# A change to a kernel

A Trainium2 kernel in raw Bass. Each change is traced through the code before it is run; then its result is given, and at the end why.

## The inputs

From the reference program:

~~~python
kernel_name = 'mk_recurrent_d2_jaxref_r8_a1a90c'
~~~

The reference program's inputs, by name, type and shape:

~~~text
L0_attn_x: float32 [4, 1024, 128]
L0_attn_g1: float32 [128]
L0_attn_b1: float32 [128]
L0_attn_Wqkv_a: float32 [128, 384]
L0_attn_bqkv_a: float32 [384]
L0_attn_Wp_a: float32 [128, 128]
L0_attn_bp_a: float32 [128]
L0_attn_Wqkv_s: float32 [128, 384]
L0_attn_bqkv_s: float32 [384]
L0_attn_Wo_s: float32 [128, 128]
L0_attn_bo_s: float32 [128]
L0_attn_Wo: float32 [128, 128]
L0_attn_bo: float32 [128]
L0_attn_gm: float32 [128]
L0_attn_bm: float32 [128]
L0_attn_W1: float32 [128, 512]
L0_attn_b1m: float32 [512]
L0_attn_W2: float32 [512, 128]
L0_attn_b2m: float32 [128]
L0_ffn_W_fc: float32 [512, 128]
L0_ffn_ln_w: float32 [512]
L0_ffn_ln_b: float32 [512]
L0_ffn_W_proj: float32 [128, 512]
L1_attn_wq: float32 [1024, 128]
L1_attn_wk: float32 [1024, 128]
L1_attn_wv: float32 [1024, 128]
L1_attn_wo: float32 [128, 1024]
L1_ffn_w_gate: float32 [352, 128]
L1_ffn_w_up: float32 [352, 128]
L1_ffn_w_down: float32 [128, 352]
~~~

## The kernel

This version passes the check below. Parts that the changes do not touch are left out, as marked.

~~~python
from contextlib import ExitStack
import numpy as np
import concourse.bass as bass
from concourse import mybir
F32 = mybir.dt.float32
F32R = mybir.dt.float32r
BF16 = mybir.dt.bfloat16
I32 = mybir.dt.int32
ALU = mybir.AluOpType
ACT = mybir.ActivationFunctionType
X = mybir.AxisListType.X
NB, L, C = 4, 1024, 128
P = 128
T = L // P
H0, E0 = 16, 8
GR, GH = 4, 4
HH = 2 * GH
H1, E1 = 16, 64
FF, FB = 512, 4
FI = 352
QB = 16
# ... lines 22 to 24 left out
LN_EPS = 1e-5
# ... lines 26 to 32 left out
R_BV, R_BO, R_B2 = 0, 256, 384
R_N = 512
JOBS = (
    [("xaT", "a", 0), ("ks", "a", 1), ("qa", "a", 2), ("ka", "v", 3), ("qs", "a", 1), ("xnT", "v", 0),
     ("v0", "v", 2), ("v1", "v", 3), ("ktok", "a", 0), ("kv", "v", 1),
     ("den", "v", 2), ("inter", "a", 3),
     ("sumT", "a", 0), ("fT_0", "a", 1), ("mixed", "v", 2), ("fT_1", "a", 3), ("fT_2", "a", 0), ("fT_3", "a", 1),
# ... lines 40 to 50 left out
    def __init__(self, sem, per_seq, before=0):
        self.sem, self.per_seq, self.before = sem, per_seq, before
# ... lines 53 to 72 left out
def place_uses():
    size = [1 if name in range(4) else 2 for name in USES]
    last, first_bank = [-4, -3, -2, -1], []
    for u, n in enumerate(size):
        _, at = min((max(last[at:at + n]), at) for at in range(0, 4, n))
        first_bank.append(at)
        last[at:at + n] = [u] * n
    before = []
    last = [u - NU for u in last]
    for u, n in enumerate(size):
        at = first_bank[u]
        before.append(max(last[at:at + n]))
# ... lines 85 to 92 stand in the diff
            return ctx.enter_context(nc.sbuf_tensor(name, shape, dt))
        def sem(name):
            return ctx.enter_context(nc.semaphore(name))
        def sig(name, per_seq, before=0):
            return Signal(sem(name), per_seq, before)
# ... lines 98 to 100 left out
        row = sb("row", [P, R_N])
# ... lines 102 to 121 left out
        xs = sb("xs", [P, T, C])
        xn = sb("xn", [P, T, C])
        xa = sb("xa", [P, T, C])
        tmp = sb("tmp", [P, T, C])
        st = sb("st", [P, 8, T])
        hst = sb("hst", [P, 5, T])
        xnT = sb("xnT", [P, L])
        xaT = sb("xaT", [P, L])
        big = sb("big", [P, 8 * L])
        big0, big1 = big[:, 0:4 * L], big[:, 4 * L:8 * L]
# ... lines 132 to 135 left out
        NQ = T * FI
        work = sb("work", [P, 4 * NQ])
        kaT, qf, kf, z0, z1, z2, z3, interT, ktok_, state_ = (work[:, k * L:(k + 1) * L] for k in range(10))
        ktok, state = (w.rearrange("p (t c) -> p t c", t=T) for w in (ktok_, state_))
        qa_, qz_, qy_, qs_ = (work[:, k * NQ:(k + 1) * NQ] for k in range(4))
        val = sb("val", [P, T, 2 * C])
        rdenT = kaT
        winT = sb("winT", [P, L])
        linT = sb("linT", [P, L])
        sumT = sb("sumT", [P, L])
        x1 = sb("x1", [P, T, C])
        s0 = sb("s0", [P, T, C])
        gate = sb("gate", [P, T, C])
        xc = sumT[:, :].rearrange("p (t c) -> p t c", t=T)
        wnat = x1[:, 0:2 * 3, :].rearrange("p (k t) c -> p k t c", k=2)
        wdn = s0[:, :, :].rearrange("p t c -> p (t c)")[:, 0:FI]
# ... lines 152 to 157 left out
        den = sb("den", [P, 4, GH])
# ... lines 159 to 166 left out
        y_hi, y_lo, x_hi, x_lo = (sb(name, [P, L], F32R)[:, :] for name in ("y_hi", "y_lo", "x_hi", "x_lo"))
        Z = linT[:, :].rearrange("p (t c) -> p t c", t=T)
        pb = [probs[:, k * L:(k + 1) * L] for k in range(4)]
# ... lines 170 to 173 left out
        qfm = [w[:, :, :] for w in (x1, s0, gate)]
        vdiff = interT.rearrange("p (t c) -> p t c", t=T)
        qsc = sb("qsc", [P, 2, NQ // QB])
        hh = big0[:, 0:NQ].rearrange("p (t n) -> p t n", t=T)
        hq = big1[:, 0:NQ].rearrange("p (t n) -> p t n", t=T)
        sg = sb("sg", [P, 2, FI])
        hqT = big0[:, 0:3 * L].rearrange("p (k r) -> p k r", k=3)
# ... lines 181 to 185 left out
        def jflat(name):
            return flat(JOBS[JOB[name]][2])
        def jtiles(name):
            return tiles(JOBS[JOB[name]][2])
# ... lines 190 to 195 left out
        x_in = sig("x_in", 16)
# ... lines 197 to 200 left out
        by_v = sig("drained_by_vector", sum(e == "v" for _, e, _ in JOBS))
        by_a = sig("drained_by_scalar", sum(e == "a" for _, e, _ in JOBS))
        v_own = sem("v_own")
        stat_in = sig("stat_in", 5)
        rstd_out = sig("rstd_out", 5)
        xn_ready = sig("xn_ready", 5)
# ... lines 207 to 212 left out
        win_exp = sig("win_exp", 32)
        win_rden = sig("win_rden", 32)
        win_norm = sig("win_norm", 32)
        win_tr = sig("win_tr", 32)
# ... lines 217 to 222 stand in the diff
        win_out = sig("win_out", T)
        lin_a = sig("lin_a", 32)
        lin_am = sig("lin_am", 32)
        lin_pv = sig("lin_pv", 32)
        lin_out = sig("lin_out", T)
# ... lines 228 to 247 left out
        fsign = sig("fp4_sign", 2)
        fscale = sig("fp4_scale", 1)
# ... lines 250 to 255 left out
        def drained(eng, b, name):
            k = JOB[name]
            eng.wait_ge(*(by_v if JOBS[k][1] == "v" else by_a)(b, drained_count(k)))
        @block.sync
        def _(sp):
# ... lines 261 to 264 left out
            sp.dma_start(row[:, :], rtab.partition_broadcast(P)).then_inc(loaded, 16)
# ... lines 266 to 271 left out
            def load_x(b):
                sp.dma_start(xs[:, :, :], x[b].rearrange("(t p) c -> p t c", p=P)).then_inc(x_in.sem, 16)
            def sequence(b, last):
                sp.wait_ge(*xn_ready(b, 4))
                load_x(b if last else b + 1)
                with sp.Fori(0, H1) as h:
                    sp.wait_ge(t_full, b * (H1 * NT) + h * NT + (2 + T_IDX["B"] + 1))
# ... lines 279 to 284 left out
            with sp.Fori(0, NB - 1) as b:
# ... lines 286 to 288 left out
            sp.wait_ge(*x_in(NB, 16))
            sp.wait_ge(hw_in, 16 * (NB * H1 + 2))
        @block.gpsimd
        def _(pool):
# ... lines 293 to 297 left out
            def rstd(b, k, dst, src):
                pool.wait_ge(*stat_in(b, k + 1))
                pool.tensor_tensor(dst, src, mhalf[:, :], ALU.pow).then_inc(rstd_out.sem, 1)
            def first_norms(b):
                rstd(b, 0, st[:, 3, :], st[:, 2, :])
                rstd(b, 1, st[:, 5, :], st[:, 4, :])
            first_norms(0)
            with pool.Fori(0, NB) as b:
                steps = [0]
                def step(ins):
                    steps[0] += 1
                    ins.then_inc(p_own.sem, 1)
                def link(ins):
                    step(ins)
                    pool.wait_ge(*p_own(b, steps[0]))
# ... lines 313 to 318 stand in the diff
                        pool.wait_ge(*stored(b, 0))
                    if n >= 3:
                        pool.wait_ge(*lin_a(b, 4 * (n - 2)))
                    pool.tensor_tensor(qfm[n % 3], qf[:, n * P:(n + 1) * P].unsqueeze(1).broadcast_to([P, HH, P]),
                                       hmask.unsqueeze(2).broadcast_to([P, HH, P]), ALU.mult)\
                        .then_inc(qfm_ready.sem, 1)
                for s in range(4 * T):
# ... lines 326 to 329 left out
                    pool.tensor_tensor(p[:, :, :], p[:, :, :],
                                       rdn[:, s % 4, :].unsqueeze(2).broadcast_to([P, GH, P]),
# ... lines 332 to 335 left out
                for k in range(3, 5):
                    rstd(b, k, st[:, 3, :], st[:, 2, :])
                first_norms(b + 1)
                b3 = lambda ap: ap.rearrange("p (n q) -> p n q", q=QB)
                scale = lambda k: qsc[:, k, :].unsqueeze(2).broadcast_to([P, NQ // QB, QB])
                pool.wait_ge(*fsign(b, 2))
                pool.wait_ge(*fscale(b, 1))
# ... lines 343 to 345 left out
                def over(k):
                    mid, half_steps = midpoints[k]
                    step(pool.tensor_scalar(z[k % 2], qa_, mid, half_steps, ALU.is_gt, ALU.mult))
                link(pool.tensor_tensor(b3(qa_), b3(qa_), scale(1), ALU.mult))
                step(pool.tensor_tensor(b3(qs_), b3(qs_), scale(0), ALU.mult))
                step(pool.tensor_scalar(qy_, qa_, 0.25, None, ALU.is_gt))
                over(0)
                for k in range(len(midpoints)):
                    pool.wait_ge(*p_own(b, steps[0]))
                    step(pool.tensor_tensor(qy_, qy_, z[k % 2], ALU.add))
# ... lines 356 to 358 left out
                pool.tensor_tensor(hq_, qy_, qs_, ALU.mult).then_inc(hq_ready.sem, 1)
                assert steps[0] == p_own.per_seq, steps
        @block.scalar
        def _(act):
            act.wait_ge(loaded, 16 * 9)
            for dst, src in ((ident_b, C_ID), (causal_b, C_CAUS)):
                act.activation(dst[:, :], cst[:, src:src + P], ACT.Copy).then_inc(set_a, 1)
            for k in range(2):
                act.activation(qs_[:, k * 3 * P:(k + 1) * 3 * P], wnat[:, k, :, :].rearrange("p t c -> p (t c)"),
                               ACT.Sign).then_inc(set_a, 1)
            act.activation(qs_[:, 6 * P:6 * P + FI], wdn[:, :], ACT.Sign).then_inc(set_a, 1)
            act.wait_ge(set_v, 16)
            act.sem_inc(u_free, NU)
            with act.Fori(0, NB) as b:
# ... lines 373 to 375 left out
                act.activation(xaT[:, :], jflat("xaT"), ACT.Identity, bias=vec[:, V_B1:V_B1 + 1],
                               scale=vec[:, V_G1:V_G1 + 1]).then_inc(by_a.sem, 1)
                def features(job, neg_part, pos_part, bias, minus_bias, scale):
                    full(job)
                    act.activation(neg_part[:, :], jflat(job), ACT.Relu, bias=minus_bias, scale=-scale)\
                       .then_inc(feat_neg.sem, 1)
                    act.activation(pos_part[:, :], jflat(job), ACT.Relu, bias=bias, scale=scale).then_inc(by_a.sem, 1)
# ... lines 383 to 386 left out
                for j in range(HH):
                    ins = act.activation(qam[:, 0:T // 2, j, :], jtiles("qa")[:, 0:T // 2, :], ACT.Identity,
                                         bias=bqa_m[:, j:j + 1], scale=hmask_s[:, j:j + 1])
                ins.then_inc(by_a.sem, 1)
                features("qs", z0, z1, bqs_s[:, 0:1], bqs_neg[:, 0:1], WIN_SCALE)
                full("ktok")
                act.activation(ktok[:, :, :], jtiles("ktok"), ACT.Copy).then_inc(by_a.sem, 1)
# ... lines 394 to 399 left out
                for s in range(4 * T):
# ... lines 401 to 406 left out
                    for j in range(GH):
                        ins = act.activation(pr[s % 4][:, j, :], S[:, j, P:2 * P], ACT.Exp,
                                             bias=nmx[:, s % 4, j:j + 1], accum_out=den[:, s % 4, j:j + 1])
# ... lines 410 to 412 left out
                full("inter")
                act.activation(interT[:, P:L], jflat("inter")[:, P:L], ACT.Copy).then_inc(by_a.sem, 1)
# ... lines 415 to 423 left out
                def drain_fT(f):
                    full(f"fT_{f}")
                    act.activation(hidT[:, f, :], jflat(f"fT_{f}"), ACT.Identity,
# ... lines 427 to 429 left out
                act.activation(sumT[:, :], jflat("sumT"), ACT.Identity, bias=bsum[:, 0:1]).then_inc(by_a.sem, 1)
# ... lines 431 to 433 left out
                act.activation(gate[:, :, :], jtiles("ffn"), ACT.Silu).then_inc(by_a.sem, 1)
                full("hT")
                act.activation(xaT[:, :], jflat("hT"), ACT.Identity, bias=vec[:, V_BM:V_BM + 1],
                               scale=vec[:, V_GM:V_GM + 1]).then_inc(by_a.sem, 1)
                for f in range(FB):
                    full(f"w1_{f}")
                    act.activation(h1T[:, f, :], jflat(f"w1_{f}"), ACT.Gelu,
                                   bias=vec[:, V_B1M + f:V_B1M + f + 1]).then_inc(by_a.sem, 1)
                def gate_and_up():
                    for t in range(T):
                        full(f"gu_{t}")
                        if t >= 2:
                            act.wait_ge(*by_v(b, drained_count(JOB[f"gu_{t - 2}"])))
                        act.activation(sg[:, t % 2, :], jflat(f"gu_{t}")[:, 0:FI], ACT.Silu).then_inc(up_done.sem, 1)
                    act.wait_ge(*by_v(b, drained_count(JOB[f"gu_{T - 1}"])))
                    hidden = hh.rearrange("p t n -> p (t n)")
                    act.activation(qa_[:, :], hidden, ACT.Abs)
                    act.activation(qs_[:, :], hidden, ACT.Sign).then_inc(fsign.sem, 1)
                act.wait_ge(*xn_ready(b, 4))
                act.activation(qs_[:, 0:L], xn[:, :, :].rearrange("p t c -> p (t c)"), ACT.Sign)\
                   .then_inc(fsign.sem, 1)
                drained(act, b, "x1T")
                act.activation(x_hi, xnT[:, :], ACT.Copy).then_inc(x_hi_ready.sem, 1)
                def l1_head(i, first):
                    for u, use in enumerate(USES):
                        if use == "Y":
# ... lines 460 to 482 stand in the diff
                    act.activation(hqT[0:n, k, :], jflat(f"hqT_{k}")[0:n, :], ACT.Copy).then_inc(by_a.sem, 1)
                full("down")
                act.activation(gate[:, :, :], jtiles("down"), ACT.Silu).then_inc(by_a.sem, 1)
        @block.vector
        def _(dve):
            own = [0]
            def bc(ap, n):
                return ap.unsqueeze(2).broadcast_to([P, ap.shape[1], n])
            def bcm(ap, n):
                return ap.unsqueeze(1).broadcast_to([P, n, ap.shape[1]])
            def fp4(link, src, dst, sgn, nblk):
                a = qa_[:, 0:nblk * QB]
                z = qz_[:, 0:nblk * QB]
                y = qy_[:, 0:nblk * QB]
                sc, rs = qsc[:, 0, 0:nblk], qsc[:, 1, 0:nblk]
                b3 = lambda ap: ap.rearrange("p (n q) -> p n q", q=QB)
                link(dve.tensor_reduce(sc, b3(src), X, ALU.max, apply_absolute_value=True))
                link(dve.tensor_scalar(sc, sc, 1.0 / 6.0, 1e-12, ALU.mult, ALU.max))
                link(dve.reciprocal(rs, sc))
                link(dve.tensor_tensor(b3(y), b3(src), bc(rs, QB), ALU.mult))
                link(dve.scalar_tensor_tensor(a, y, -1.0, y, ALU.mult, ALU.max))
                link(dve.tensor_scalar(z, a, 5.0, 2.0, ALU.is_gt, ALU.mult))
                link(dve.scalar_tensor_tensor(y, a, 3.5, z, ALU.is_gt, ALU.add))
                link(dve.scalar_tensor_tensor(z, a, 2.5, y, ALU.is_gt, ALU.add))
                link(dve.tensor_scalar(y, z, 2.0, None, ALU.mult))
                link(dve.scalar_tensor_tensor(z, a, 1.75, y, ALU.is_gt, ALU.add))
                link(dve.scalar_tensor_tensor(y, a, 1.25, z, ALU.is_gt, ALU.add))
                link(dve.scalar_tensor_tensor(z, a, 0.75, y, ALU.is_gt, ALU.add))
                link(dve.scalar_tensor_tensor(y, a, 0.25, z, ALU.is_gt, ALU.add))
                link(dve.scalar_tensor_tensor(b3(z), b3(sgn), 0.5, bc(sc, QB), ALU.mult, ALU.mult))
                return dve.tensor_tensor(dst, y, z, ALU.mult)
            def slink(ins):
                own[0] += 1
                ins.then_inc(v_own, 1)
                dve.wait_ge(v_own, own[0])
            dve.wait_ge(loaded, 16 * 9)
            dve.wait_ge(pool_const, 4)
            for k, w in enumerate((W_FC, W_PROJ)):
                dve.tensor_reduce(rsum[:, k:k + 1], wts[:, w:w + FF], X, ALU.add, apply_absolute_value=True)\
                   .then_inc(set_v, 1)
            dve.wait_ge(set_pe, 1)
            slink(dve.tensor_scalar(half[:, 0:2], bank(0)[:, 0:2], 1.0 / (FF * C), 1e-6, ALU.mult, ALU.add))
            slink(dve.tensor_scalar(half[:, 2:4], half[:, 0:2], -0.5, None, ALU.mult))
            slink(dve.tensor_scalar(half[:, 0:2], half[:, 0:2], 0.5, None, ALU.mult))
            for k, w in enumerate((W_FC, W_PROJ)):
                m = wts[:, w:w + FF]
                slink(dve.tensor_scalar(qa_[:, 0:FF], m, half[:, 2 + k:3 + k], None, ALU.is_lt))
                slink(dve.scalar_tensor_tensor(qz_[:, 0:FF], m, half[:, k:k + 1], qa_[:, 0:FF], ALU.is_gt, ALU.subtract))
# ... lines 531 to 538 left out
            dve.tensor_tensor(bsum[:, :], vec[:, V_BPA:V_BPA + 1], vec[:, V_BOS:V_BOS + 1], ALU.add).then_inc(set_v, 1)
            dve.wait_ge(set_a, 5)
            for k in range(2):
                src = wnat[:, k, :, :].rearrange("p t c -> p (t c)")
                fp4(slink, src, src, qs_[:, k * 3 * P:(k + 1) * 3 * P], 3 * P // QB).then_inc(set_v, 1)
                dve.wait_ge(set_v, 17 + k)
            fp4(slink, wdn[:, :], wdn[:, :], qs_[:, 6 * P:6 * P + FI], FI // QB).then_inc(set_v, 1)
# ... lines 546 to 550 left out
                dve.tensor_copy(wdT[0:n, k, :], bank(2 + k)[0:n, 2 * P:3 * P]).then_inc(set_v, 1)
            dve.wait_ge(t_full, 1)
            dve.tensor_copy(G_hi[:, :], bank(4)[:, 0:P]).then_inc(g_hi_ready, 1)
            dve.wait_ge(g_hi_ready, 1)
            dve.tensor_tensor(G_lo[:, :], bank(4)[:, 0:P], G_hi[:, :], ALU.subtract).then_inc(t_free, 1)
# ... lines 556 to 573 stand in the diff
                dve.tensor_scalar(st[:, 4, :], st[:, 7, :], LN_EPS, None, ALU.add).then_inc(stat_in.sem, 1)
# ... lines 575 to 581 stand in the diff
                def link(ins):
                    own[0] += 1
                    ins.then_inc(v_own, 1)
                    dve.wait_ge(v_own, b * V_STEPS + (setup_steps + own[0]))
                def full(name):
                    dve.wait_ge(*filled(b, JOB[name] + 1))
                full("qa")
                for j in range(HH):
                    ins = dve.tensor_scalar(qam[:, T // 2:T, j, :], jtiles("qa")[:, T // 2:T, :],
                                            hmask_s[:, j:j + 1], bqa_m[:, j:j + 1], ALU.mult, ALU.add)
                ins.then_inc(masked_q.sem, 1)
                full("ka")
                dve.tensor_scalar(kaT[:, :], jflat("ka"), vec[:, V_BKA:V_BKA + 1], None, ALU.add)\
                   .then_inc(by_v.sem, 1)
                for k, (pos_part, ee, ff) in enumerate(((z3, z2, kf), (z1, z0, qf))):
                    if k:
                        full("xnT")
                        dve.tensor_copy(xnT[:, :], jflat("xnT")).then_inc(by_v.sem, 1)
                    dve.wait_ge(*feat_exp(b, k + 1))
                    dve.scalar_tensor_tensor(ff[:, :], ee[:, :], 0.0001, pos_part[:, :], ALU.add, ALU.add)\
                       .then_inc(feat.sem, 1)
                for k in range(2):
                    full(f"v{k}")
                    dve.tensor_tensor(val[:, 4 * k:4 * k + 4, :],
                                      jflat(f"v{k}").rearrange("p (t n) -> p t n", n=2 * C),
                                      bcm(row[:, R_BV:R_BV + 2 * C], 4), ALU.add).then_inc(by_v.sem, 1)
                full("kv")
                dve.tensor_tensor(tmp[:, 0:T - 1, :], jtiles("kv")[:, 0:T - 1, :],
                                  bcm(cst[:, C_BLK:C_BLK + P], T - 1), ALU.mult).then_inc(by_v.sem, 1)
                def beside_window(s):
                    if s == 1:
                        drained(dve, b, "kv")
                        link(dve.tensor_copy(state[:, 1, :], tmp[:, 0, :]))
                    if 2 <= s < T:
                        if s > 2:
                            dve.wait_ge(*state_step(b, s - 2))
                        dve.tensor_tensor(state[:, s, :], state[:, s - 1, :], tmp[:, s - 1, :], ALU.add)\
                           .then_inc(state_step.sem, 1)
                    if s == T:
                        dve.wait_ge(*feat(b, 2))
                        link(dve.tensor_tensor_scan(z0[:, :], kf[:, :], kf[:, :], 0.0, ALU.add, ALU.bypass))
# ... lines 623 to 626 left out
                def win_front(s):
                    n = s // 4
                    S = pair[s % 2][:, :, :].rearrange("p a n -> p (a n)").rearrange("p (j k) -> p j k", j=GH)
                    if s < 4:
                        scores_there(s)
                        own[0] += 1
                        dve.memset(poke[:, s:s + 1], 0.0).then_inc(v_own, 1)
                    before = S[:, :, 0:P] if n else bcm(neg[:, :], GH)
                    link(dve.copy_predicated(S[:, :, P:2 * P], bcm(cst[:, C_JGT:C_JGT + P].bitcast(I32), GH), before))
                    dve.tensor_reduce(nmx[:, s % 4, :], S[:, :, P:2 * P], X, ALU.max, negate=True)\
                       .then_inc(win_max.sem, 1)
                def win_recip(s):
                    dve.wait_ge(*win_exp(b, s + 1))
                    dve.reciprocal(rdn[:, s % 4, :], den[:, s % 4, :]).then_inc(win_rden.sem, 1)
                def win_mask(s):
# ... lines 642 to 646 left out
                    dve.tensor_tensor(ptc[s % 3][:, :, :], ptp[s % 3][:, :, :], bcm(cst[:, C_KLE:C_KLE + P], GH),
                                      ALU.mult).then_inc(win_pt.sem, 1)
                def pick(n):
                    link(dve.tensor_tensor(ext[:, :, :], bank(6 + n % 2).rearrange("p (j r) -> p j r", j=GH),
                                           bc(gmask, P), ALU.mult))
                    return ext[:, :, :].rearrange("p j r -> p r j")
                def win_extract(n):
                    dve.wait_ge(*win_pv(b, 4 * n + 4))
                    dve.tensor_reduce(winT[:, n * P:(n + 1) * P], pick(n), X, ALU.add).then_inc(win_out.sem, 1)
# ... lines 656 to 665 left out
                def lin_evac(s):
# ... lines 667 to 669 left out
                    dve.tensor_tensor(am[s % 3][:, :, :], bank(s % 4).rearrange("p (j r) -> p j r", j=GH),
                                      bcm(cst[:, C_KLE:C_KLE + P], GH), ALU.mult).then_inc(lin_am.sem, 1)
                def lin_extract(n):
                    at = slice(n * P, (n + 1) * P)
                    dve.wait_ge(*lin_pv(b, 4 * n + 4))
                    link(dve.tensor_reduce(red[:, :], pick(n), X, ALU.add))
                    src = red
                    if n:
                        link(dve.tensor_tensor(red2[:, :], red[:, :], interT[:, at], ALU.add))
# ... lines 679 to 691 stand in the diff
                        dve.wait_ge(*fc_gelu(b, T))
                        dve.tensor_scalar(hst[:, 1, :], hst[:, 0, :], -1.0 / FF, None, ALU.mult)\
                           .then_inc(hid_mean.sem, 1)
                    if s == 24:
                        dve.wait_ge(*hid_sq(b, 1))
                        dve.tensor_scalar(hst[:, 3, :], hst[:, 2, :], 1.0 / FF, LN_EPS, ALU.mult, ALU.add)\
                           .then_inc(stat_in.sem, 1)
                    if s == 27:
                        dve.wait_ge(*rstd_out(b, 3))
                    if 27 <= s < 27 + T:
                        t = s - 27
# ... lines 703 to 711 stand in the diff
                full("mlp")
                dve.tensor_tensor(s0[:, :, :], jtiles("mlp"), s0[:, :, :], ALU.add).then_inc(by_v.sem, 1)
                drained(dve, b, "ffn")
                drained(dve, b, "mlp")
                link(dve.tensor_tensor(tmp[:, :, :], s0[:, :, :], gate[:, :, :], ALU.mult))
                link(dve.tensor_tensor(x1[:, :, :], tmp[:, :, :], xs[:, :, :], ALU.add))
                center(link, b, 4, x1[:, :, :])
                dve.tensor_tensor(xn[:, :, :], xc[:, :, :], bc(st[:, 3, :], C), ALU.mult).then_inc(xn_ready.sem, 1)
                dve.wait_ge(*xn_ready(b, 4))
                full("x1T")
                dve.tensor_copy(xnT[:, :], jflat("x1T")).then_inc(by_v.sem, 1)
# ... lines 723 to 731 stand in the diff
                    for t in range(T):
                        dve.wait_ge(*up_done(b, t + 1))
                        dve.tensor_tensor(hh[:, t, :], jflat(f"gu_{t}")[:, 512:512 + FI], sg[:, t % 2, :],
                                          ALU.mult).then_inc(by_v.sem, 1)
                    drained(dve, b, f"gu_{T - 1}")
                def l_front(i, k):
                    q = ORDER[k]
                    dve.wait_ge(u_full, i * NU + USE[q] + 1)
                    dve.tensor_reduce(nm1[:, q:q + 1], used(q)[:, 0:(q + 1) * P], X, ALU.max, negate=True)\
                       .then_inc(l_max, 1)
                def l_normalize(i, k):
                    q, w = ORDER[k], (ORDER[k] + 1) * P
                    dve.wait_ge(u_free, i * NU + (NU + USE[q] + 1))
                    dve.reciprocal(rd1[:, q:q + 1], dn1[:, q:q + 1]).then_inc(l_own, 1)
# ... lines 746 to 748 left out
                def l_evac(i, k, first):
                    q = ORDER[k]
                    for g, js in enumerate(groups_of(q)):
# ... lines 752 to 754 left out
                        if pi >= NPT or not first:
                            dve.wait_ge(l_pv, i * NPV + pi - NPT + 1)
                        dve.tensor_copy(pt[pi % NPT][:, 0:len(js), :],
                                        bank(4 + ti % 2).rearrange("p (j r) -> p j r", j=4)[:, 0:len(js), :])\
                           .then_inc(t_free, 1)
                def y_rest(i):
# ... lines 761 to 767 stand in the diff
                    if not first:
# ... lines 769 to 774 stand in the diff
                            n = T_IDX["G"] + 2
                            dve.wait_ge(t_full, i * NT + n + 1)
                            dve.tensor_copy(G_hi[:, :], bank(4 + n % 2)[:, 0:P]).then_inc(g_hi_ready, 1)
                            dve.wait_ge(g_hi_ready, i + 2)
                            dve.tensor_tensor(G_lo[:, :], bank(4 + n % 2)[:, 0:P], G_hi[:, :], ALU.subtract)\
                               .then_inc(t_free, 1)
                        if k == FOLD_AT["B"]:
                            n = T_IDX["B"] + 2
                            dve.wait_ge(t_full, i * NT + n + 1)
                            dve.tensor_copy(Bv[:, :], bank(4 + n % 2)[:, 0:P]).then_inc(t_free, 1)
                        if k >= T_LAG:
                            l_evac(i, k - T_LAG, first)
                        if k:
                            l_normalize(i, k - 1)
# ... lines 789 to 806 stand in the diff
                l_normalize(tail, 7)
                l_evac(tail, 7, False)
                dve.wait_ge(l_pv, (b + 1) * (H1 * NPV))
                dve.tensor_copy(s0[:, :, :], tiles(3)).then_inc(acc_out.sem, 1)
                drained(dve, b, "down")
                dve.wait_ge(*acc_out(b, 1))
                link(dve.tensor_tensor(tmp[:, :, :], s0[:, :, :], gate[:, :, :], ALU.mult))
                dve.tensor_tensor(x1[:, :, :], tmp[:, :, :], x1[:, :, :], ALU.add).then_inc(ready, 1)
                assert own[0] == V_STEPS, own[0]
        @block.tensor
        def _(pe):
# ... lines 818 to 843 left out
            with pe.Fori(0, NB) as b:
                def begin(name):
                    k = before_on_pair(JOB[name])
                    if k is not None:
                        drained(pe, b, JOBS[k][0])
                def end(ins):
                    ins.then_inc(filled.sem, 1)
                def transpose_tiles(name, src):
                    begin(name)
                    for t in range(T):
                        ins = pe.transpose(jtiles(name)[:, t, :], src[:, t, :], ident)
                    end(ins)
                def wide(name, lhsT, rhs):
                    begin(name)
                    for a in range(2):
                        ins = mm(jflat(name)[:, a * 512:(a + 1) * 512], lhsT, rhs[:, a * 512:(a + 1) * 512])
                    end(ins)
                pe.wait_ge(*xn_ready(b, 2))
                transpose_tiles("xaT", xa)
                drained(pe, b, "xaT")
# ... lines 864 to 867 left out
                transpose_tiles("xnT", xn)
                pe.wait_ge(*masked_q(b, 1))
                for k in range(2):
                    begin(f"v{k}")
                    for t in range(4 * k, 4 * k + 4):
                        for a, w in enumerate((W_QKVA, W_QKVS)):
                            at = (t % 4) * 2 * C + a * C
                            ins = mm(jflat(f"v{k}")[:, at:at + C], xaT[:, t * P:(t + 1) * P],
# ... lines 876 to 879 left out
                for t in range(T):
                    ins = pe.transpose(jtiles("ktok")[:, t, :], kf[:, t * P:(t + 1) * P], ident)
                end(ins)
                begin("kv")
                drained(pe, b, "ktok")
                drained(pe, b, "v1")
                for n in range(T - 1):
                    ins = mm(jtiles("kv")[:, n, :], ktok[:, n, :], val[:, n, C:2 * C])
                end(ins)
                for s in range(4 * T + 5):
                    if s == 1:
                        drained(pe, b, "kv")
# ... lines 892 to 934 left out
                    ins = mm(jtiles("inter")[:, n, :], state[:, n, :], qf[:, n * P:(n + 1) * P])
                end(ins)
                for s in range(4 * T + 2):
# ... lines 938 to 947 left out
                    if s < T:
                        if s >= 2:
                            pe.wait_ge(*fc_gelu(b, s - 1))
                        elif s == 0:
                            drained(pe, b, "den")
                            drained(pe, b, "xnT")
                        mm(bank(4 + s % 2), xnT[:, s * P:(s + 1) * P], wfc).then_inc(fc_full.sem, 1)
                    u = s - 2
                    if 0 <= u:
# ... lines 957 to 960 left out
                        elif u == 0:
                            drained(pe, b, "inter")
# ... lines 963 to 966 left out
                for a in range(2):
                    at = slice(a * 512, (a + 1) * 512)
# ... lines 969 to 980 left out
                drained(pe, b, "sumT")
                for t in range(T):
                    ins = mm(jtiles("mixed")[:, t, :], sumT[:, t * P:(t + 1) * P], wts[:, W_O:W_O + C])
# ... lines 984 to 987 left out
                drained(pe, b, "fT_3")
# ... lines 989 to 993 left out
                pe.wait_ge(*xn_ready(b, 3))
                transpose_tiles("hT", xa)
                drained(pe, b, "hT")
# ... lines 997 to 999 left out
                drained(pe, b, "w1_3")
# ... lines 1001 to 1005 left out
                pe.wait_ge(*xn_ready(b, 4))
                transpose_tiles("x1T", xn)
                pe.wait_ge(*x_lo_ready(b, 1))
                drained(pe, b, "mlp")
                drained(pe, b, "w1_1")
                def gate_and_up():
                    pe.wait_ge(*xn_ready(b, 5))
                    transpose_tiles("xqT", xa)
                    drained(pe, b, "xqT")
                    for t in range(T):
                        begin(f"gu_{t}")
                        for k in range(2):
                            ins = mm(jflat(f"gu_{t}")[:, k * 512:k * 512 + FI], xaT[:, t * P:(t + 1) * P],
                                     wgT[:, k, :])
                        end(ins)
                    drained(pe, b, f"gu_{T - 1}")
                def free(i, name):
                    pe.wait_ge(u_free, i * NU + (NU + USE_BEFORE[USE[name]] + 1))
                def three_passes(o, hi, lo, at):
                    mm(o, hi, x_hi[:, at], stop=False)
                    mm(o, hi, x_lo[:, at], start=False, stop=False)
                    return mm(o, lo, x_hi[:, at], start=False)
                def proj_y(i, first):
                    free(i, "Y")
                    pe.wait_ge(t_free, i * NT + (2 if first else T_IDX["G"] + 3 - NT))
                    for a in range(2):
                        at = slice(a * 512, (a + 1) * 512)
                        ins = three_passes(used("Y")[:, at], G_hi[:, :], G_lo[:, :], at)
                    ins.then_inc(u_full, 1)
                def proj_z(i, first):
                    free(i, "Z")
                    pe.wait_ge(t_free, i * NT + (2 if first else T_IDX["B"] + 3 - NT))
                    for t in range(T):
                        at = slice(t * P, (t + 1) * P)
                        ins = mm(used("Z")[:, at], xnT[:, at], Bv[:, :])
                    ins.then_inc(u_full, 1)
                def scores(i, k):
# ... lines 1043 to 1048 left out
                    y = slice(q * P, w)
                    for at in range(0, w, 512):
                        to = max(min(w, at + 512), at + 256)
                        three_passes(S[:, at:to], y_hi[:, y], y_lo[:, y], slice(at, to))
# ... lines 1053 to 1064 left out
                def pv(i, k, first):
# ... lines 1066 to 1068 left out
                    clears = first and q == next(x for x in ORDER if x // 4 == q // 4)
# ... lines 1070 to 1076 left out
                def l1_head(i, first):
                    proj_y(i, first)
                    if not first:
                        transposes(i - 1, 5)
                        pv(i - 1, 4, False)
                        transposes(i - 1, 6)
                    scores(i, 0)
                    if not first:
                        pv(i - 1, 5, False)
                        transposes(i - 1, 7)
                    scores(i, 1)
# ... lines 1088 to 1096 stand in the diff
                            if k == FOLD_AT[name]:
                                fold(i, name)
                        if k >= T_LAG:
# ... lines 1100 to 1109 stand in the diff
                transposes(tail, 6)
                pv(tail, 5, False)
                transposes(tail, 7)
                pv(tail, 6, False)
                pv(tail, 7, False)
                pe.wait_ge(t_free, (b + 1) * (H1 * NT) + 2)
                pe.wait_ge(*hq_ready(b, 1))
                for k in range(3):
                    n = min(P, FI - k * P)
                    begin(f"hqT_{k}")
                    for t in range(T):
                        ins = pe.transpose(jtiles(f"hqT_{k}")[0:n, t, :], hq[:, t, k * P:k * P + n], ident)
                    end(ins)
                begin("down")
                drained(pe, b, "hqT_2")
                pe.wait_ge(*acc_out(b, 1))
                for t in range(T):
                    for k in range(3):
                        n = min(P, FI - k * P)
                        ins = mm(jtiles("down")[:, t, :], hqT[0:n, k, t * P:(t + 1) * P], wdT[0:n, k, :],
                                 start=(k == 0), stop=(k == 2))
                end(ins)
                drained(pe, b, "down")
def kernel(**inputs):
    import concourse.bacc as bacc
    from concourse.bass_utils import run_bass_kernel_spmd
    a = {k.removeprefix("L"): np.asarray(v) for k, v in inputs.items()}
    heads = lambda w: w.reshape(H1, E1, C)
# ... lines 1138 to 1164 left out
    args.append(nc.dram_tensor("out", (NB, L, C), F32, kind="ExternalOutput").ap())
# ... lines 1166 to 1168 left out
~~~

## The check

Each version is built for the chip and then run in the instruction-level simulator with its race detector on. The run must end, and the outputs must be finite and agree with the reference within bounds. A version can fail by a data race, a semaphore race, a deadlock, NaN or inf, wrong values, a read of memory that it has not written, or a refusal by the build. The simulator fills memory that was never written with NaN and refuses most reads of bytes that still belong to an earlier tile. The race detector takes semaphore waits and drains, with what follows from them, as order. Queue order serves between TensorE's matmuls and transposes, except in the row-tile case below; on another engine it does not order a compute instruction's write after an earlier compute instruction's read, whatever the distance. It also counts as data races, when nothing orders them, two engines on one PSUM bank and 32-partition quadrant, reads included; two matmuls from different row tiles of one tiling mode into one bank and quadrant; and two Pool instructions in which different Q7 cores both read or both write the same 16 partitions, the cores being counted from each operand's start partition. A wait on an engine's compute instruction covers its earlier compute instructions. Most reads of SBUF or PSUM bytes last written under another tensor's name are refused, padding included.

## Change 1, to the kernel above

~~~diff
--- before.py
+++ after.py
@@ -85,8 +85,9 @@
         last[at:at + n] = [u] * n
     return first_bank, before
 USE_BANK, USE_BEFORE = place_uses()
+HEADS_PEELED = 4
 HEADS_UNROLLED = 3
-V_STEPS = 109
+V_STEPS = 115
 def program(nc, x, head_w, wtab, vtab, rtab, ctab, w_gate, w_up, w_down, out):
     with ExitStack() as ctx:
         def sb(name, shape, dt=F32):
@@ -217,6 +218,7 @@
         win_pt = sig("win_pt", 32)
         win_pc = sig("win_pc", 32)
         masked_q = sig("masked_q", 1)
+        xb_ready = sig("xb_ready", 1)
         vdiff_ready = sig("vdiff_ready", 1)
         qfm_ready = sig("qfm_ready", T)
         win_pv = sig("win_pv", 32)
@@ -313,6 +315,8 @@
                 drained(pool, b, "v1")
                 pool.tensor_tensor(vdiff[:, 1:T, :], val[:, 1:T, 0:C], val[:, 0:T - 1, 0:C], ALU.subtract)\
                     .then_inc(vdiff_ready.sem, 1)
+                pool.tensor_tensor(xa[:, :, :], xn[:, :, :], row[:, R_BO:R_BO + C].unsqueeze(1)
+                                   .broadcast_to([P, T, C]), ALU.add).then_inc(xb_ready.sem, 1)
                 def mask_queries(n):
                     if n == 0:
                         pool.wait_ge(*feat(b, 2))
@@ -460,23 +464,24 @@
                             act.wait_ge(u_full, i * NU + u + 1)
                             act.activation(y_hi, used("Y"), ACT.Copy, scale=L1_SCALE).then_inc(u_free, 1)
                         elif use == "Z":
-                            if first:
-                                gate_and_up()
                             act.wait_ge(u_full, i * NU + u + 1)
                             if not first:
                                 act.wait_ge(l_pv, i * NPV)
                             act.activation(Z[:, :, :].rearrange("p t c -> p (t c)"), used("Z"), ACT.Copy)\
                                .then_inc(u_free, 1)
+                            if first:
+                                gate_and_up()
                         else:
                             k, w = ORDER.index(use), (use + 1) * P
                             act.wait_ge(l_max, i * T + k + 1)
                             act.activation(pb[k % 4][:, 0:w], used(use)[:, 0:w], ACT.Exp,
                                            bias=nm1[:, use:use + 1], accum_out=dn1[:, use:use + 1])\
                                .then_inc(u_free, 1)
-                l1_head(b * H1, True)
-                with act.Fori(0, (H1 - 1) // HEADS_UNROLLED) as h:
+                for k in range(HEADS_PEELED):
+                    l1_head(b * H1 + k, k == 0)
+                with act.Fori(0, (H1 - HEADS_PEELED) // HEADS_UNROLLED) as h:
                     for k in range(HEADS_UNROLLED):
-                        l1_head(b * H1 + h * HEADS_UNROLLED + (k + 1), False)
+                        l1_head(b * H1 + h * HEADS_UNROLLED + (HEADS_PEELED + k), False)
                 for k in range(3):
                     n = min(P, FI - k * P)
                     full(f"hqT_{k}")
@@ -556,18 +561,25 @@
             dve.wait_ge(t_full, 2)
             dve.tensor_copy(Bv[:, :], bank(5)[:, 0:P]).then_inc(t_free, 1)
             setup_steps = own[0]
+            def center_step(link, src, step):
+                if step == 0:
+                    link(dve.tensor_reduce(st[:, 0, :], src, X, ALU.add))
+                    link(dve.tensor_scalar(st[:, 1, :], st[:, 0, :], -1.0 / C, None, ALU.mult))
+                if step == 1:
+                    link(dve.tensor_tensor(xc[:, :, :], src, bc(st[:, 1, :], C), ALU.add))
+                if step == 2:
+                    link(dve.tensor_tensor(tmp[:, :, :], xc[:, :, :], xc[:, :, :], ALU.mult))
+                if step == 3:
+                    link(dve.tensor_reduce(st[:, 6, :], tmp[:, :, :], X, ALU.add))
+                if step == 4:
+                    dve.tensor_scalar(st[:, 2, :], st[:, 6, :], 1.0 / C, LN_EPS, ALU.mult, ALU.add)\
+                       .then_inc(stat_in.sem, 1)
             def center(link, b, k, src):
-                link(dve.tensor_reduce(st[:, 0, :], src, X, ALU.add))
-                link(dve.tensor_scalar(st[:, 1, :], st[:, 0, :], -1.0 / C, None, ALU.mult))
-                link(dve.tensor_tensor(xc[:, :, :], src, bc(st[:, 1, :], C), ALU.add))
-                link(dve.tensor_tensor(tmp[:, :, :], xc[:, :, :], xc[:, :, :], ALU.mult))
-                link(dve.tensor_reduce(st[:, 6, :], tmp[:, :, :], X, ALU.add))
-                dve.tensor_scalar(st[:, 2, :], st[:, 6, :], 1.0 / C, LN_EPS, ALU.mult, ALU.add)\
-                   .then_inc(stat_in.sem, 1)
+                for step in range(5):
+                    center_step(link, src, step)
                 dve.wait_ge(*rstd_out(b, k + 1))
-            def first_norms(link, b):
-                dve.wait_ge(*x_in(b, 16))
-                center(link, b, 0, xs[:, :, :])
+            def first_norms_end(link, b):
+                dve.wait_ge(*rstd_out(b, 1))
                 dve.tensor_tensor(xn[:, :, :], xc[:, :, :], bc(st[:, 3, :], C), ALU.mult).then_inc(xn_ready.sem, 1)
                 link(dve.tensor_tensor(st[:, 1, :], st[:, 3, :], st[:, 3, :], ALU.mult))
                 link(dve.scalar_tensor_tensor(st[:, 7, :], st[:, 6, :], 1.0 / C, st[:, 1, :], ALU.mult, ALU.mult))
@@ -575,7 +587,9 @@
                 dve.wait_ge(*rstd_out(b, 2))
                 dve.wait_ge(*xn_ready(b, 1))
                 dve.tensor_tensor(xa[:, :, :], xn[:, :, :], bc(st[:, 5, :], C), ALU.mult).then_inc(xn_ready.sem, 1)
-            first_norms(slink, 0)
+            dve.wait_ge(*x_in(0, 16))
+            center(slink, 0, 0, xs[:, :, :])
+            first_norms_end(slink, 0)
             setup_steps = own[0]
             with dve.Fori(0, NB) as b:
                 own[0] = 0
@@ -679,13 +693,18 @@
                         src = red2
                     dve.tensor_tensor(linT[:, at], src[:, :], rdenT[:, at], ALU.mult).then_inc(lin_out.sem, 1)
                 full("den")
-                link(dve.tensor_scalar(z1[:, :], jflat("den"), 1e-6, None, ALU.add))
-                dve.reciprocal(rdenT[:, :], z1[:, :]).then_inc(by_v.sem, 1)
-                drained(dve, b, "den")
-                drained(dve, b, "inter")
+                dve.tensor_scalar(z1[:, :], jflat("den"), 1e-6, None, ALU.add).then_inc(by_v.sem, 1)
                 for s in range(4 * T + 3):
                     if s < 4 * T:
                         lin_evac(s)
+                    if s == 9:
+                        drained(dve, b, "inter")
+                    if s % 4 == 1 and s // 4 < T:
+                        at = slice(s // 4 * P, (s // 4 + 1) * P)
+                        if s == 1:
+                            drained(dve, b, "den")
+                        own[0] += 1
+                        dve.reciprocal(rdenT[:, at], z1[:, at]).then_inc(v_own, 1)
                     if s >= 6 and s % 4 == 2 and s // 4 - 1 < T:
                         lin_extract(s // 4 - 1)
                     if s == 10:
@@ -703,9 +722,9 @@
                         dve.tensor_scalar(hid[:, t, :], hid[:, t, :], hst[:, 1, t:t + 1], hst[:, 4, t:t + 1],
                                           ALU.add, ALU.mult).then_inc(hid_norm.sem, 1)
                 full("mixed")
-                dve.tensor_tensor(tmp[:, :, :], jtiles("mixed"), xn[:, :, :], ALU.add).then_inc(by_v.sem, 1)
+                dve.wait_ge(*xb_ready(b, 1))
+                dve.tensor_tensor(s0[:, :, :], jtiles("mixed"), xa[:, :, :], ALU.add).then_inc(by_v.sem, 1)
                 drained(dve, b, "mixed")
-                link(dve.tensor_tensor(s0[:, :, :], tmp[:, :, :], bcm(row[:, R_BO:R_BO + C], T), ALU.add))
                 center(link, b, 3, s0[:, :, :])
                 dve.tensor_tensor(xa[:, :, :], xc[:, :, :], bc(st[:, 3, :], C), ALU.mult).then_inc(xn_ready.sem, 1)
                 link(dve.tensor_tensor(s0[:, :, :], s0[:, :, :], bcm(row[:, R_B2:R_B2 + C], T), ALU.add))
@@ -723,9 +742,6 @@
                 drained(dve, b, "x1T")
                 dve.wait_ge(*x_hi_ready(b, 1))
                 dve.tensor_tensor(x_lo, xnT[:, :], x_hi, ALU.subtract).then_inc(x_lo_ready.sem, 1)
-                dve.wait_ge(*fsign(b, 1))
-                fp4(link, xn[:, :, :].rearrange("p t c -> p (t c)"), xa[:, :, :].rearrange("p t c -> p (t c)"),
-                    qs_[:, 0:L], L // QB).then_inc(xn_ready.sem, 1)
                 def gate_and_up():
                     full("xqT")
                     dve.tensor_copy(xaT[:, :], jflat("xqT")).then_inc(by_v.sem, 1)
@@ -761,7 +777,22 @@
                     dve.wait_ge(u_free, i * NU + (NU + USE["Y"] + 1))
                     dve.scalar_tensor_tensor(y_lo, used("Y"), L1_SCALE, y_hi, ALU.mult, ALU.subtract)\
                        .then_inc(y_lo_ready, 1)
-                def l1_head(i, first):
+                def beside_heads(s):
+                    sc, rs = qsc[:, 0, :], qsc[:, 1, :]
+                    if s == 4:
+                        link(dve.tensor_reduce(sc, hh.rearrange("p t (n q) -> p (t n) q", q=QB), X, ALU.max,
+                                               apply_absolute_value=True))
+                    if s == 6:
+                        link(dve.tensor_scalar(sc, sc, 1.0 / 6.0, 1e-12, ALU.mult, ALU.max))
+                        link(dve.reciprocal(rs, sc))
+                        dve.tensor_scalar(sc, sc, 0.5, None, ALU.mult).then_inc(fscale.sem, 1)
+                    if s == 8:
+                        dve.wait_ge(*x_in(b + 1, 16))
+                    if 8 <= s < 13:
+                        center_step(link, xs[:, :, :], s - 8)
+                    if s == 15:
+                        first_norms_end(link, b + 1)
+                def l1_head(i, first, number=HEADS_PEELED):
                     if not first:
                         l_evac(i - 1, 5, False)
                     y_rest(i)
@@ -769,6 +800,12 @@
                         l_evac(i - 1, 6, False)
                     for k in range(T):
                         l_front(i, k)
+                        beside_heads(number * T + k)
+                        if first and k == 0:
+                            dve.wait_ge(*fsign(b, 1))
+                            fp4(link, xn[:, :, :].rearrange("p t c -> p (t c)"),
+                                xa[:, :, :].rearrange("p t c -> p (t c)"), qs_[:, 0:L], L // QB)\
+                                .then_inc(xn_ready.sem, 1)
                         if first and k == 1:
                             gate_and_up()
                         if k == FOLD_AT["G"]:
@@ -789,18 +826,11 @@
                         elif not first:
                             l_normalize(i - 1, 7)
                             l_evac(i - 1, 7, False)
-                    if first:
-                        sc, rs = qsc[:, 0, :], qsc[:, 1, :]
-                        link(dve.tensor_reduce(sc, hh.rearrange("p t (n q) -> p (t n) q", q=QB), X, ALU.max,
-                                               apply_absolute_value=True))
-                        link(dve.tensor_scalar(sc, sc, 1.0 / 6.0, 1e-12, ALU.mult, ALU.max))
-                        link(dve.reciprocal(rs, sc))
-                        dve.tensor_scalar(sc, sc, 0.5, None, ALU.mult).then_inc(fscale.sem, 1)
-                        first_norms(link, b + 1)
-                l1_head(b * H1, True)
-                with dve.Fori(0, (H1 - 1) // HEADS_UNROLLED) as h:
+                for k in range(HEADS_PEELED):
+                    l1_head(b * H1 + k, k == 0, k)
+                with dve.Fori(0, (H1 - HEADS_PEELED) // HEADS_UNROLLED) as h:
                     for k in range(HEADS_UNROLLED):
-                        l1_head(b * H1 + h * HEADS_UNROLLED + (k + 1), False)
+                        l1_head(b * H1 + h * HEADS_UNROLLED + (HEADS_PEELED + k), False)
                 tail = (b + 1) * H1 - 1
                 l_evac(tail, 5, False)
                 l_evac(tail, 6, False)
@@ -1088,9 +1118,9 @@
                     if not first:
                         pv(i - 1, 6, False)
                         pv(i - 1, 7, False)
-                    else:
+                    proj_z(i, first)
+                    if first:
                         gate_and_up()
-                    proj_z(i, first)
                     for k in range(2, T):
                         scores(i, k)
                         for name in ("G", "B"):
@@ -1100,10 +1130,11 @@
                             transposes(i, k - T_LAG)
                         if k >= PV_LAG:
                             pv(i, k - PV_LAG, first)
-                l1_head(b * H1, True)
-                with pe.Fori(0, (H1 - 1) // HEADS_UNROLLED) as h:
+                for k in range(HEADS_PEELED):
+                    l1_head(b * H1 + k, k == 0)
+                with pe.Fori(0, (H1 - HEADS_PEELED) // HEADS_UNROLLED) as h:
                     for k in range(HEADS_UNROLLED):
-                        l1_head(b * H1 + h * HEADS_UNROLLED + (k + 1), False)
+                        l1_head(b * H1 + h * HEADS_UNROLLED + (HEADS_PEELED + k), False)
                 tail = (b + 1) * H1 - 1
                 transposes(tail, 5)
                 pv(tail, 4, False)
~~~

### Trace

1. Hunks in order.
   - Constants: `HEADS_PEELED = 4`, `V_STEPS` 109→115.
   - New signal `xb_ready`, one per sequence.
   - Pool writes `xa = xn + row[R_BO]` after `vdiff`.
   - Scalar: in head 0, `gate_and_up` moves after the Z copy. Four heads are peeled.
   - Vector: `center` is split into `center_step`, and `first_norms` becomes `first_norms_end`.
   - Vector `den`: z1 now carries the `by_v` increment, and the reciprocal is cut into 8 slices inside the lin loop. The wait on `inter` moves to s == 9.
   - `mixed` writes `s0` directly from `xa`.
   - `fp4` of `xn` moves into head 0 after `l_front(i, 0)`.
   - `beside_heads` spreads the scale work (s = 4, 6) and the next norms (s = 8..12, 15).
   - TensorE: `proj_z` goes before `gate_and_up`. Four heads are peeled.

2. Does 115 hold?
   - Removed: the link on z1 (-1) and the link on the `row` add (-1).
   - Added: eight `own[0] += 1` reciprocals (+8).
   - Centre: five links before, and steps 0, 0, 1, 2, 3 give five after. `first_norms_end` keeps two.
   - The scale work keeps three, `fp4` keeps fourteen.
   - 109 + 6 = 115, so `assert own[0] == V_STEPS` holds.

3. Do steps fire once only? `beside_heads(number * T + k)` sees 0..31 for heads 0..3. Looped heads use the default number 4, so s is at least 32 and nothing fires. Loop trips are (16-4)/3 = 4, covering i offsets 4..15. All three engines use the same counts, and the sync engine's loop over 16 heads is unchanged and waits on `t_full`.

4. Reciprocal slices.
   - Slice n is written at s = 4n+1: s = 1, 5, ..., 29. It is read by `lin_extract(n)` at s = 4n+6: 6, 10, ..., 34.
   - Is the read ordered? The reciprocal increments `v_own` with no wait of its own, but `link(dve.tensor_reduce(red...))` in the same `lin_extract` waits for a later `v_own` count, which includes the slice. Closed for first, middle and last.
   - The z1 read: `drained(dve, b, "den")` at s == 1 precedes the first slice, and the one increment keeps `by_v` counts equal to JOBS.
   - z1 is work[4096:5120] and rdenT is work[0:1024]. Before those bytes are rewritten by `fp4` or the next sequence, many links have waited on later counts.

5. The `inter` wait at s == 9.
   - `interT` is first read by `lin_extract(1)` at s = 10, since n = 0 skips it. Closed.
   - `lin_extract(0)` at s = 6 reads bank 6 through `pick(0)`. It waits `lin_pv(b, 4)`, and TensorE issues those after `drained(pe, b, "inter")` at u == 0, so the Scalar read of that bank is finished.
   - TensorE reuses banks 4 and 5 for fc after `drained(pe, b, "den")`. That increment now rides on the very instruction that reads those banks. Closed.

6. Pool write of `xa`.
   - The earlier reader is the `xaT` transpose. Pool waits `drained(pool, b, "v1")`. v1 is made from `xaT`, after `drained(pe, b, "xaT")`, so the transposes are done.
   - Its inputs `xn` and `row` come before the Vector `v1` increment, and Vector waited `loaded`, 16*9. The order is transitive.
   - Operands are [P, T, C] in SBUF, two inputs at partition 0; an add is legal there.
   - The reader is `dve.wait_ge(*xb_ready(b, 1))` before `mixed`. The later rewrites of `xn` and `xa` by Vector follow that wait, which closes the write after Pool's read.
   - Whether another name aliases `xa` in this span lies in left-out lines.

7. `s0` as the `mixed` output. `s0` is `qfm[1]`, read by TensorE in the lin loop. `full("mixed")` comes from a TensorE instruction after those, so the reads are finished. `drained(dve, b, "mixed")` precedes the centre's read of `s0`. The sum mixed + xn + bo is unchanged apart from rounding.

8. Head 0: can it lock?
   - TensorE: Y, scores 0, scores 1, Z, then gate, which waits `xn_ready(b, 5)`.
   - Vector: `y_rest`, `l_front(0)`, `fp4` (waits `fsign` 1, issued by Scalar before its heads), `l_front(1)`, then gate, which waits on `xqT`.
   - Scalar: Y copy, exps of the first two scores, Z copy, gate.
   - `free(i, "Z")` needs at most those two exps. They need `l_max` 1 and 2, and Vector supplies both before its gate. `proj_z` therefore completes, Scalar copies Z and reaches its gate, TensorE receives `xn_ready` 5 from `fp4`, and `sg` and `gu_t` alternate. No cycle.
   - Would Scalar need `up_done` earlier? Vector's gate waits on it only after `l_front(1)`, by which point Scalar's path is free.

9. Z and gate banks. The uses live in banks 0..3 and transposes in 4 and 5. The gate's banks are in left-out JOBS lines. The gate ends with `drained(pe, b, f"gu_{T - 1}")`, before transposes need banks 4 and 5. That fits pairs 2 and 3, which Z does not touch. Z's write over an earlier use is gated by `free`. linT's TensorE readers came before head 0.

10. Scratch of the moved `fp4`. It writes qa_, qz_ and qy_ prefixes and `xa`, and reads `qs_[0:L]`. Scalar rewrites qa_ and qs_ only after the `gu_7` count, which Vector increments after `fp4`. Closed.

11. Scale work. At s = 4 `hh` is complete, because gate at k = 1 ended with `drained`. At s = 6 the links order sc and rs, then the final halving increments `fscale`. Pool waits for it before reading `qsc`, and Vector writes `qsc` no more this sequence.

12. Next norms.
    - s = 8 waits `x_in(b + 1, 16)`. The sync engine loads after `xn_ready(b, 4)`, before its head loop, even in the last sequence.
    - Steps at s = 8..12 fill st[0], st[1], xc, tmp, st[6], st[2]; nothing printed in heads 1 rewrites them before s = 15.
    - Pool sits in `first_norms(b + 1)` before its `fsign` and `fscale` waits. It needs stat counts 1 (s = 12) and 2 (s = 15). Neither Vector step waits on Pool's quantising, so Pool then proceeds to `hq_ready`, which is needed only after the heads.
    - At s = 15 `xn` and `xa` are overwritten. The Sign read is covered by `fsign` 1 and the `xqT` transposes by `full("xqT")`.
    - `xn_ready` moves from 5 to 7 in order, and older waits are `>=`.

13. Peeled heads 1..3 run with `first` False and i = b*16 + k, the same counter formulas as looped heads.

14. Weighing: no fault was found. The riskiest new access is the Pool write of `xa`, closed by `drained(pool, b, "v1")` before it and `xb_ready(b, 1)` after it. The head 0 reorder is next, closed by `l_front(i, 1)` preceding the Vector gate. What remains is hidden aliases and bank assignments. The forecast is a pass.

Verdict before the run: it passes the check (chance of passing: 88 in 100).

### Result

The version passed the check.

## Why change 1 passed

A near version deadlocked:

~~~text
DeadlockException: Deadlock detected!
simulate(): machine quiescent with 7 timeline(s) still parked — deadlock:
  Core 0: PL waits for DVE, DVE waits for ACT, ACT waits for PE, PE waits for PL.
  The program has branches, so an instruction said to be still to come may never run.
  Core 0: PL is stuck at I-342 (TensorTensor, kernel.py:302): stat_in (Sem109) is 6 and must be >= 7. DVE I-2217 (TensorScalarPtr, kernel.py:716) adds 1 on each pass of its loop, and DVE is stuck in that loop at I-3970; 3 more instructions would add to it.
[cut]
~~~

From that version to this one:

~~~diff
--- before.py
+++ after.py
@@ -88,5 +88,5 @@
 HEADS_PEELED = 4
 HEADS_UNROLLED = 3
-V_STEPS = 113
+V_STEPS = 115
 def program(nc, x, head_w, wtab, vtab, rtab, ctab, w_gate, w_up, w_down, out):
     with ExitStack() as ctx:
@@ -793,5 +793,5 @@
                     if s == 15:
                         first_norms_end(link, b + 1)
-                def l1_head(i, first, n=HEADS_PEELED):
+                def l1_head(i, first, number=HEADS_PEELED):
                     if not first:
                         l_evac(i - 1, 5, False)
@@ -801,5 +801,5 @@
                     for k in range(T):
                         l_front(i, k)
-                        beside_heads(n * T + k)
+                        beside_heads(number * T + k)
                         if first and k == 0:
                             dve.wait_ge(*fsign(b, 1))
~~~

The easiest place to break is which value reaches `beside_heads(number * T + k)`. The body of `l1_head` itself assigns `n = T_IDX["G"] + 2` and `n = T_IDX["B"] + 2`. The parameter `number` is untouched by these, so heads 0 to 3 pass s = 0..31 and s = 15 runs `first_norms_end`.

The near version named the parameter `n`. After the first fold of a head, `n * T + k` is at least 16, since `n` is at least 2 and T is 8, so no step fires. Its `V_STEPS = 113` is two short of 115, which equals the two links of `first_norms_end`. The lost step is therefore s = 15 (head 1, k = 7). The links at s = 6 still ran, so the first rebinding likely falls at k = 6; the `FOLD_AT` values are not printed.

The message agrees. Setup gives `stat_in` 2, sequence 0 adds three (k = 2, 3, 4), and the centring at s = 12 makes 6. The seventh increment is in the skipped `first_norms_end`. Pool waits for it in `rstd`, before it can give `hq_ready`. TensorE then likely waits for `hq_ready`, Scalar for `hqT`, and Vector for Scalar. The rule is Python's name binding, read from the code. The assertion did not object because the constant had been set to the short count.

On a chip. No chip run of this version is shown, and a pass in the simulator leaves that open.

The trace in hindsight. The forecast was right. Step 2's recount to 115 and step 12, which says that Pool needs "2 (s=15)", are the deciding ones: the near run stops at exactly that missing increment. Step 3 holds that heads 0..3 see "0..31", which is true, but it never tests whether the body rebinds the name in the argument; the printed `n = T_IDX[...]` lines beside `number` were the risk. Step 9's banks for the gate and Z, and step 8's "at most those two exps", rest on left-out `JOBS` and `USES` lines. Step 6 leaves aliases of `xa` open. The pass settles these doubts for the checker only.

To carry over. When a Python emitter takes a counter as a parameter that selects one-time steps, check that its body does not assign the same name before the last use. Derive the expected step count from the intended steps, since a constant fitted to the emitted count hides a skipped one.
